# A change to a kernel

A Trainium2 kernel in raw Bass. Each change is traced through the code before it is run; then its result is given, and at the end why.

## The inputs

From the reference program:

~~~python
kernel_name = 'mk_metaformer_d2_conv_nhwc512_r4_a82363'
~~~

The reference program's inputs, by name, type and shape:

~~~text
x: float32 [16, 16, 16, 128]
L0_conv_Wq: float32 [128, 64]
L0_conv_bq: float32 [64]
L0_conv_Wk: float32 [128, 64]
L0_conv_bk: float32 [64]
L0_conv_Wv: float32 [128, 64]
L0_conv_bv: float32 [64]
L0_conv_Wr: float32 [64, 128]
L0_conv_br: float32 [128]
L0_ffn_Wg: float32 [128, 8]
L0_ffn_W1: float32 [8, 128, 512]
L0_ffn_b1: float32 [8, 512]
L0_ffn_W2: float32 [8, 512, 128]
L0_ffn_b2: float32 [8, 128]
L1_conv_kernel: float32 [3, 3, 16, 128]
L1_conv_bias: float32 [128]
L1_ffn_W1: float32 [512, 128]
L1_ffn_b1: float32 [512]
L1_ffn_W2: float32 [512, 512]
L1_ffn_b2: float32 [512]
L1_ffn_W3: float32 [128, 512]
L1_ffn_b3: float32 [128]
~~~

## The kernel

This version passes the check below. Parts that the changes do not touch are left out, as marked.

~~~python
from contextlib import ExitStack
import concourse.bass as bass
from concourse import mybir
F32 = mybir.dt.float32
F16 = mybir.dt.float16
BF16 = mybir.dt.bfloat16
ACT = mybir.ActivationFunctionType
ALU = mybir.AluOpType
AX = mybir.AxisListType
B, HW, C = 16, 16, 128
NPOS = HW * HW
TOK = B * NPOS
TILE = 512
IPT = TILE // NPOS
NT = TOK // TILE
PAIRS = NT // 2
QT = TILE // 128
DIM = 64
NE, HID = 8, 512
MC = HID // 128
TAPS = 9
PAD = HW + 2
STEPS = NPOS - 1
DT = 1.0 / STEPS
SUM = 4 * B
FULL = 6 * B
SCALE_V = 2.0 ** 8
SCALE_Y = 2.0 ** 18
SCALE_U = 2.0 ** 16
COEF = (DT / 2, DT, DT / 6)
COEF_OF = (0, 0, 1, 2)
LN_CONV, LN_TOK = 1e-6, 1e-5
GROUPS = NT * NE
SPG = 2
# ... lines 35 to 43 stand in the diff
S_STAT = S_TAIL + 1
S_CONV = S_STAT + 2 * NT
S_OUT = S_CONV + 2 * B
CONV_START = 4
CONV_PER_SLOT = (2, 2, 3, 3, 2, 2, 3, 2, 2, 2, 2, 2)
OGB = 4
OG = B // OGB
S_PLAIN = S_OUT + OG
# ... lines 52 to 54 left out
def build(nc, scores, x, wkq, wv, wr, bkq, bv, br, wg, w1, b1, w2, b2, ck, cb, r1, r2, r3, r3n, rb1, rb2, rb3, ident,
          iota, sel_e, out):
    ctx = ExitStack()
    with ctx:
        def sb(name, shape, dt=F32):
            return ctx.enter_context(nc.sbuf_tensor(name, shape, dt))
        def sem(name):
            return ctx.enter_context(nc.semaphore(name))
        X = sb("X", [128, TOK])
        N = sb("N", [128, TOK])
        ONES = sb("ONES", [128, 128])
        ID = sb("ID", [128, 128])
        D4 = sb("D4", [128, 4, TILE])
        SQ4 = sb("SQ4", [128, 4, TILE])
# ... lines 69 to 75 left out
        KQ = D
        V = sb("V", [DIM, 2, TILE])
# ... lines 78 to 96 left out
        W1HL, W2HL = sb("W1HL", [128, 2 * NE * HID], F16), sb("W2HL", [128, 2 * NE * HID], F16)
# ... lines 98 to 100 left out
        B1 = sb("B1", [128, NE * MC])
        B2 = sb("B2", [128, NE])
        B1E, B2E = sb("B1E", [128, MC]), sb("B2E", [128, 1])
# ... lines 104 to 108 left out
        G16 = G[:, 0:2048].bitcast(F16).rearrange("p (h m n) -> p h m n", h=2, m=MC)
# ... lines 110 to 115 left out
        NHL = sb("NHL", [128, TOK])
        W1F = NHL[:, :]
        NH = NHL[:, 0:TOK // 2].bitcast(F16)
        NL = NHL[:, TOK // 2:TOK].bitcast(F16)
# ... lines 120 to 122 left out
        NPF, NPH, NPL = (a.rearrange("p (y x) -> p y x", y=PAD) for a in
                         (G[:, 0:PADDED], G[:, PADDED:3 * PADDED // 2].bitcast(F16),
                          G[:, 3 * PADDED // 2:2 * PADDED].bitcast(F16)))
        CKH, CKL = sb("CKH", [128, TAPS * 128], F16), sb("CKL", [128, TAPS * 128], F16)
        PNH, PNL = sb("PNH", [128, PT], F16), sb("PNL", [128, PT], F16)
# ... lines 128 to 130 left out
        PGH = SQ[:, 0, :].bitcast(F16)[:, 0:2 * MC * PT].rearrange("p (a n) -> p a n", a=2)
        PGL = SQ[:, 1, :].bitcast(F16)[:, 0:2 * MC * PT].rearrange("p (a n) -> p a n", a=2)
        PACC = SD[:, 0, :].rearrange("p (e n) -> p e n", e=NE)
        PMO = sb("PMO", [128, PT])
        RH2, RL2 = sb("RH2", [128, MC, MC, 128], F16), sb("RL2", [128, MC, MC, 128], F16)
        RH3, RL3 = sb("RH3", [128, MC, 128], F16), sb("RL3", [128, MC, 128], F16)
        RHU = sb("RHU", [128, 3, MC, MC, 128], F16)
        RLU = sb("RLU", [128, 3, MC, MC, 128], F16)
        IDU, IDV = sb("IDU", [128, 128], BF16), sb("IDV", [128, 128], BF16)
        RB1, RB2 = sb("RB1", [128, MC]), sb("RB2", [128, MC])
        RB3, RB3D = sb("RB3", [128, 1]), sb("RB3D", [128, 1])
        G0 = sb("G0", [128, MC])
        CW = sb("CW", [128, MC, B])
        CI = sb("CI", [128, 4, MC, 2, B], F16)
# ... lines 145 to 150 stand in the diff
        Y = sb("Y", [128, B])
        YB = sb("YB", [128, B])
        UNSCALE = sb("UNSCALE", [128, B])
        HA, HB = sb("HA", [128, MC, 2, B], F16), sb("HB", [128, MC, 2, B], F16)
        HSS = sb("HSS", [128, MC, 2, B], F16)
        XIN = N[:, :].rearrange("p (t q c) -> p t q c", t=NT, q=QT)
        YS = N[:, :].rearrange("p (b s) -> p b s", b=B)
# ... lines 158 to 164 stand in the diff
        x_tr, x_c = sem("x_tr"), sem("x_c")
        ln_mean, ln_dev, ln_sq, ln_var, ln_log, ln_sd, ln_out = (
            sem("ln_" + k) for k in ("mean", "dev", "sq", "var", "log", "sd", "out"))
        at_pk, at_pv, at_kq, at_v, at_mk, at_mv, at_exp = (sem("at_" + k) for k in ("pk", "pv", "kq", "v", "mk", "mv", "exp"))
        at_tr, at_tk, at_prod, at_rp, at_gd, at_gds = (sem("at_" + k) for k in ("tr", "tk", "prod", "rp", "gd", "gds"))
        at_o, at_ot, at_y, at_x = (sem("at_" + k) for k in ("o", "ot", "y", "x"))
        g_l, g_v, g_e, g_ss, g_st, g_stc, g_sc = (sem("g_" + k) for k in ("l", "v", "e", "ss", "st", "stc", "sc"))
        pm_n, pm_s, pm_h, pm_g, pm_hi, pm_lo, pm_w, pm_e, pm_x, pm_ln, cv_p = (
# ... lines 173 to 186 stand in the diff
            return bass.ts(2 * i + par, TILE)
        SMALL = [(WKQ[:, :], wkq), (WV[:, :], wv), (WR[:, :], wr), (BKQ[:, :], bkq),
                 (BV[:, :], bv), (BR[:, :], br), (WG[:, :], wg), (B1[:, :], b1), (B2[:, :], b2),
                 (CB[:, :], cb), (IOTA[:, :], iota), (SELE[:, :, :], sel_e)]
        ODE = [(RB1[:, :], rb1), (RB2[:, :], rb2), (RB3[:, :], rb3), (R1K[:, :], r1), (R2F, r2), (R3F, r3), (R3N, r3n)]
        flat_w, quarters = "p e m n -> p (e m n)", "p (q n) -> p q n"
        def quarter(q):
            parts = [(W1H.rearrange(flat_w), W1L.rearrange(flat_w), W1F, SCALE_M),
                     (W2H.rearrange(flat_w), W2L.rearrange(flat_w), W2F, SCALE_M),
                     (RH2[:].rearrange(flat_w), RL2[:].rearrange(flat_w), R2F, SCALE_V),
                     (RH3[:].rearrange("p m n -> p (m n)"), RL3[:].rearrange("p m n -> p (m n)"), R3F, DT / 6 * SCALE_Y),
                     (CKH[:, :], CKL[:, :], CK[:, :, :].rearrange("p t n -> p (t n)"), SCALE_C)]
            return [(*(a.rearrange(quarters, q=4)[:, bass.ds(q, 1)] for a in p[:3]), p[3]) for p in parts]
        def fused_quarter(q):
            return [(*(a[:, c, bass.ds(q, 1)].rearrange("p k m n -> p k (m n)") for a in (RHU, RLU)),
                     W13F[:, bass.ds(q, 1)], SCALE_U * COEF[c]) for c in range(3)]
# ... lines 203 to 209 left out
        def count(s, j, layer, h):
            return 16 * s + 4 * j + 2 * layer + h + 1
# ... lines 212 to 220 left out
        def moe_round(step, expert, i, late=True):
            def beside(slot):
                if late:
# ... lines 224 to 227 left out
        def moe_tail(step, expert):
            step(S_TAIL, False, lambda slot: expert(GROUPS - 1, slot + SLOTS))
        @block.sync
        def _(sp):
            sp.dma_start(ID[:, :], ident).then_inc(id_in, 16)
            for t in range(NT):
                sp.dma_start(XIN[:, t], x[t * TILE:(t + 1) * TILE, :].rearrange("(q p) c -> p q c", p=128)).then_inc(x_in[t], 16)
            for dst, src in SMALL:
                sp.dma_start(dst, src).then_inc(w_in, 16)
            for dst, src in ODE:
                sp.dma_start(dst, src).then_inc(rk_in, 16)
# ... lines 239 to 260 left out
        def _(gp):
            nc.gpsimd.memset(CK[:, :, :], 0.0).then_inc(ck_zero, 1)
            g = nc.gpsimd
            gp.wait_ge(rk_in, 16 * len(ODE))
            gp.wait_ge(mw_in, 32)
            gp.wait_ge(ck_in, 16 * 8)
            for q in range(4):
                for hi, _lo, src, scale in quarter(q):
                    t = g.tensor_scalar(hi, src, scale, None, ALU.mult)
# ... lines 270 to 281 stand in the diff
            def gelu_low(i, m):
                gp.wait_ge(mo_f, MC * i + m + 1)
                g.tensor_tensor(GL[:, m], GF[:, m % 2], GH[:, m], ALU.subtract).then_inc(mo_lo, 1)
            def add(i):
                gp.wait_ge(mo_y, PIECES * (i + 1))
                tok = bass.ts(i // NE if isinstance(i, int) else gp.snap(i // NE), TILE)
                g.tensor_tensor(X[:, tok], X[:, tok], TMP, ALU.add).then_inc(mo_x, 1)
# ... lines 289 to 314 stand in the diff
                g.tensor_tensor(X[:, tok], X[:, tok], TMPC, ALU.add).then_inc(cv_x, 1)
            gp.wait_ge(cv_x, B)
# ... lines 317 to 325 stand in the diff
        @block.tensor
        def _(pe):
            mm = nc.tensor.matmul
            def layer_norm(p, beside):
                def mean(t):
                    mm(PS[t][:, :], ONES[:, :], X[:, bass.ts(t, TILE)], start=True, stop=True).then_inc(ln_mean, 1)
                for t in range(NT // 2):
                    mean(t)
                for t in range(NT):
                    pe.wait_ge(ln_sq, NT * p + t + 1)
                    mm(PS[t][:, :], ONES[:, :], SQ4[:, t % 4], start=True, stop=True).then_inc(ln_var, 1)
# ... lines 337 to 341 left out
            for t in range(NT):
# ... lines 343 to 345 left out
                for q in range(QT):
                    tr = nc.tensor.transpose(PA[t % 2][:, bass.ts(q, 128)], XIN[:, t, q], ID[:, :])
# ... lines 348 to 350 left out
            def fuse(half):
                if half == 0:
                    pe.wait_ge(rk_in, 16 * len(ODE))
                    pe.wait_ge(ln_log, NT // 2)
                    for k in range(MC):
                        t = mm(PS[k][:, :], R3N[:, bass.ts(k, 128)], R1K[:, :], start=True, stop=True)
# ... lines 357 to 359 left out
            def project(i):
                for par in range(2):
                    mm(PS[4 + par][:, :], WKQ[:, :], N[:, tile(i, par)], start=True, stop=True).then_inc(at_pk, 1)
                for par in range(2):
                    mm(PS[6 + par][0:DIM, :], WV[:, :], N[:, tile(i, par)], start=True, stop=True).then_inc(at_pv, 1)
            def attention_round(i, nxt=True):
                for par in range(2):
                    pe.wait_ge(at_exp, 2 * i + par + 1)
                    for q in range(QT):
                        t = nc.tensor.transpose(PA[par][:, bass.ts(q, 128)], KQ[:, par, bass.ts(q, 128)], ID[:, :])
# ... lines 370 to 372 left out
                for par in range(2):
                    pe.wait_ge(at_tk, 2 * i + par + 1)
                    for b in range(IPT):
                        for h in range(2):
                            t = mm(PB[par][0:DIM, bass.ts(b, DIM)], TK[:, par, 2 * b + h, 0:DIM],
                                   TK[:, par, 2 * b + h, DIM:128], start=(h == 0), stop=(h == 1))
                    t.then_inc(at_gd, 1)
                for par in range(2):
                    pe.wait_ge(at_gds, 2 * i + par + 1)
                    for b in range(IPT):
                        t = mm(PA[par][:, bass.ts(b, NPOS)], GD[:, par, b], V[:, par, bass.ts(b, NPOS)],
                               start=True, stop=True)
                    t.then_inc(at_o, 1)
                for par in range(2):
                    pe.wait_ge(at_ot, 2 * i + par + 1)
                    mm(PB[par][:, :], WR[:, :], OT[:, par], start=True, stop=True).then_inc(at_y, 1)
# ... lines 389 to 395 left out
            def logits(half):
                if half == 0:
                    pe.wait_ge(w_lo, 4)
                    pe.wait_ge(ln_log, NT + NT // 2)
                    for m in range(MC):
                        t = mm(PS[1][:, m:m + 1], R1K[:, bass.ts(m, 128)], RB3[:, :], start=(m == 0), stop=(m == MC - 1))
                    t.then_inc(rk_g0, 1)
                for t in range(NT // 2 * half, NT // 2 * (half + 1)):
                    pe.wait_ge(ln_out, NT + t + 1)
                    for n in range(QT * t, QT * (t + 1)):
                        r = mm(PS[0][:, bass.ts(n, NE)], N[:, bass.ts(n, 128)], WG[:, :], start=True, stop=True)
# ... lines 407 to 409 left out
            def turn(half):
                for b in range(B):
                    t = nc.tensor.transpose(PS[4 + b // 4][0:NE, bass.ts(b % 4, 128)], GP[:, 2 * b + half], ID[:, :])
                    if b % 4 == 3:
                        t.then_inc(g_st, 1)
            pe.wait_ge(g_ss, 1)
            turn(0)
            pe.wait_ge(g_stc, 4)
            for e in range(NE):
                t = mm(PS[3][:, bass.ts(e, PT)], SELE[:, e], STC[:, :], start=True, stop=True)
# ... lines 420 to 422 left out
            def down(e):
                pe.wait_ge(pm_lo, e + 1)
                acc = PS[2][:, bass.ts(e, PT)]
                for m in range(MC):
                    c = bass.ts(m, PT)
                    mm(acc, W2H[:, e, m], PGH[:, e % 2, c], start=(m == 0), stop=False)
                    mm(acc, W2L[:, e, m], PGH[:, e % 2, c], start=False, stop=False)
                    t = mm(acc, W2H[:, e, m], PGL[:, e % 2, c], start=False, stop=(m == MC - 1))
                t.then_inc(pm_w, 1)
            for e in range(NE):
                if e >= 2:
                    pe.wait_ge(pm_g, e - 1)
                for m in range(MC):
                    h = PS[e % 2][:, bass.ts(m, PT)]
                    mm(h, W1H[:, e, m], PNH[:, :], start=True, stop=False)
                    mm(h, W1L[:, e, m], PNH[:, :], start=False, stop=False)
                    t = mm(h, W1H[:, e, m], PNL[:, :], start=False, stop=True)
# ... lines 440 to 446 left out
            mm(PA[0][:, 0:PT], ONES[:, :], XP[:, :], start=True, stop=True).then_inc(ln_mean, 1)
            pe.wait_ge(ln_sq, 2 * NT + 1)
            mm(PB[0][:, 0:PT], ONES[:, :], SQ[:, 0, 0:PT], start=True, stop=True).then_inc(ln_var, 1)
            pe.wait_ge(ck_in, 16 * 8)
            pe.wait_ge(pm_ln, 1)
            for n in range(SUB):
                y, x_ = n // 2, n % 2
                t = mm(PA[1][:, 0:B], CK[:, 3 * (y + 1) + x_ + 1], corners(PMO[:, :])[:, :, y, x_],
# ... lines 455 to 457 left out
            mm(PA[0][:, 0:B], ONES[:, :], X1[:, :], start=True, stop=True).then_inc(ln_mean, 1)
            pe.wait_ge(ln_sq, 2 * NT + 2)
            mm(PB[0][:, 0:B], ONES[:, :], SQ[:, 0, 0:B], start=True, stop=True).then_inc(ln_var, 1)
            pe.wait_ge(rk_y, 1)
            for m in range(MC):
                t = mm(PS[3][:, bass.ts(m, B)], R1K[:, bass.ts(m, 128)], Y[:, :], start=(m == 0), stop=(m == MC - 1))
            t.then_inc(rk_u0, 1)
            PP, PK = (PS[0:2], PS[2:4]), PS[4]
            W = 2 * 2 * B
# ... lines 467 to 473 stand in the diff
                        for k in ks:
                            mm(out[m // 2][:, 2 * B * (m % 2):2 * B * (m % 2) + B], lo[:, k, m], src[:, k, 0],
                               start=False, stop=False)
                def high(ks, ms, stop):
                    for m in ms:
                        for k in ks:
                            t = mm(out[m // 2][:, bass.ts(m % 2, 2 * B)], hi[:, k, m], src[:, k], start=False,
                                   stop=(stop and m % 2 == 1 and k == 3))
                    return t
                pe.wait_ge(rk_hi, count(s, j, lay, 0))
                low((0, 1), range(MC))
# ... lines 485 to 491 stand in the diff
                pe.wait_ge(rk_lo, count(s, j, lay, 1))
                high((2, 3), (0, 1), True).then_inc(rk_p, 1)
                high((1,), (3,), False)
# ... lines 495 to 506 stand in the diff
                    pe.wait_ge(mo_y, PIECES * g)
                for lay, m, k in PE_ORDER[slot] if slot < SLOTS else ():
                    if lay == 0:
                        if k == 0 and m >= 2:
                            pe.wait_ge(mo_f, MC * g + m - 1)
                        w = (W1L if k == 1 else W1H)
                        v = (NL if k == 2 else NH)[:, bass.ts(g // NE, TILE)]
# ... lines 514 to 523 left out
                    t = mm(out[:, :], w, v, start=start, stop=stop)
                    if k == 2 and lay == 0:
                        t.then_inc(mo_h, 1)
                    elif stop:
                        t.then_inc(mo_acc, 1)
            def keep_clock():
                mm(PS[7][:, :], CKH[:, 0:128], CKL[:, 0:TILE], start=True, stop=True)
            def statistics(t, slot):
                if 4 <= slot < 11 or slot == SLOTS - 1:
                    keep_clock()
                if slot < 4:
                    r = mm(PS[5][:, bass.ts(slot, 128)], ONES[:, :], X[:, bass.ds(t * TILE + 128 * slot, 128)],
# ... lines 536 to 539 left out
                if 0 <= q < 4:
                    if q == 0:
                        pe.wait_ge(st_sq, t + 1)
                    r = mm(PS[6][:, bass.ts(q, 128)], ONES[:, :], SQ[:, 0, bass.ts(q, 128)], start=True, stop=True)
                    if q == 3:
                        r.then_inc(st_var, 1)
            def conv(t, slot):
# ... lines 547 to 550 left out
                for n in range(begin, begin + CONV_PER_SLOT[c]) if c >= 0 else ():
# ... lines 552 to 556 left out
                        pe.wait_ge(cn_l, t + 1)
                    r = mm(PS[5][:, 0:NPOS], (CKL if k == 1 else CKH)[:, bass.ts(tap, 128)],
                           (NPL if k == 2 else NPH)[:, dy:dy + HW, dx:dx + HW], start=(n == 0), stop=(n == 3 * TAPS - 1))
                    if n == 3 * TAPS - 1:
                        r.then_inc(cv_p2, 1)
            def step(s, first, beside=lambda slot: None, r=0):
                for j in range(4):
# ... lines 564 to 588 stand in the diff
            pe.wait_ge(n_lo, 1)
            pe.wait_ge(g_sc, 8)
            step(0, True)
            moe_round(step, expert, -1, late=False)
            with pe.Fori(0, GROUPS - 1) as i:
                moe_round(step, expert, i)
            moe_tail(step, expert)
# ... lines 596 to 600 left out
            with pe.Fori(0, B) as t:
                for r in range(2):
                    step(S_CONV + 2 * t + r, False, lambda slot, t=t: conv(t, slot), r)
            def give(i, slot):
                keep_clock()
                q = slot - 2
                if 0 <= q < OGB:
                    if q == 0:
                        pe.wait_ge(o_s, i + 1)
                    r = nc.tensor.transpose(PS[5][:, bass.ts(q, 128)], FIRST_SUM[:, q], ID[:, :])
                    if q == OGB - 1:
                        r.then_inc(o_tr, 1)
                if slot == 7:
                    pe.wait_ge(o_c, i + 1)
            with pe.Fori(0, OG) as i:
                step(S_OUT + i, False, lambda slot, i=i: give(i, slot))
# ... lines 617 to 624 stand in the diff
                    t = nc.tensor.transpose(PS[i][:, bass.ts(q, 128)], second_sum(i)[:, q], ID[:, :])
                t.then_inc(o_tr, 1)
        @block.scalar
        def _(act):
            A = nc.scalar.activation
            def layer_norm(p, eps):
                for i in range(NT // 4):
# ... lines 632 to 701 left out
            for e in range(NE):
# ... lines 703 to 705 left out
                for m in range(MC):
                    c = bass.ts(m, PT)
                    t = A(PGF[:, e % 2, c], PS[e % 2][:, c], ACT.Gelu, bias=B1[:, MC * e + m:MC * e + m + 1], scale=1.0 / SCALE_M)
# ... lines 709 to 721 left out
            def expert(g, slot):
                first = isinstance(g, int) and g == 0
                if slot in ACT_ORDER:
                    m, full = ACT_ORDER[slot]
# ... lines 726 to 728 left out
                    else:
                        act.wait_ge(mo_h, MC * g + m + 1)
                        if m == 0:
                            act.wait_ge(b1e, g + 1)
                            if not first:
                                act.wait_ge(mo_acc, g)
                    A(GF[:, m % 2] if full else GH[:, m], PS[5 + m % 2][:, :], ACT.Gelu,
                      bias=B1E[:, m:m + 1], scale=1.0 / SCALE_M).then_inc(mo_f if full else mo_hi, 1)
            def statistics(t, slot):
                if slot == 10:
                    act.wait_ge(st_dev, t + 1)
                    A(SQ[:, 0], DD[:, bass.ts(t, TILE)], ACT.Square).then_inc(st_sq, 1)
                if slot == 14:
                    act.wait_ge(st_var, t + 1)
                    nc.scalar.copy(LV[:, bass.ts(t, TILE)], PS[6][:, :]).then_inc(cn_v, 1)
# ... lines 744 to 752 left out
            def step(s, first, beside=lambda slot: None, r=0):
                for j in range(4):
                    for lay, hi, scale in ((0, HA, SCALE_U), (1, HB, SCALE_V)):
                        for h in range(2):
                            act.wait_ge(rk_r, count(s, j, lay, h))
                            src, full = (PSUM[:, 2 * lay + h, c:c + 2 * B].rearrange("p (m b) -> p m b", m=2) for c in (SUM, FULL))
                            A(hi[:, 2 * h:2 * h + 2, 0], src, ACT.Tanh, scale=1.0 / scale).then_inc(rk_hi, 1)
                            A(full, src, ACT.Tanh, scale=1.0 / scale).then_inc(rk_f, 1)
                        beside(8 * r + 2 * j + lay)
            act.wait_ge(w_lo, 4)
            step(0, True)
            moe_round(step, expert, -1, late=False)
# ... lines 765 to 775 left out
            with act.Fori(0, B) as t:
                for r in range(2):
                    step(S_CONV + 2 * t + r, False, lambda slot, t=t: conv(t, slot), r)
# ... lines 779 to 782 left out
            with act.Fori(0, OG) as i:
                step(S_OUT + i, False, lambda slot, i=i: give(i, slot))
            with act.Fori(S_PLAIN, STEPS) as s:
# ... lines 786 to 790 left out
        def _(dve):
            v = nc.vector
            TT, TS, STT = v.tensor_tensor, v.tensor_scalar, v.scalar_tensor_tensor
            def layer_norm(p):
                for i in range(NT // 4):
                    for k in range(4):
                        dve.wait_ge(ln_mean, NT * p + 4 * i + k + 1)
                        TT(D4[:, k], X[:, bass.ts(4 * i + k, TILE)], PS[4 * i + k][:, :], ALU.subtract).then_inc(ln_dev, 1)
                    for k in range(4):
                        dve.wait_ge(ln_sd, NT * p + 4 * i + k + 1)
                        TT(N[:, bass.ts(4 * i + k, TILE)], D4[:, k], SQ4[:, k], ALU.mult).then_inc(ln_out, 1)
# ... lines 802 to 808 left out
            def maxima(i, which):
                src, done, at_m = ((KQ, at_kq, at_mk), (V, at_v, at_mv))[which]
                for par in range(2):
                    dve.wait_ge(done, 2 * i + par + 1)
                    v.tensor_reduce(NM[:, par, bass.ts(which, IPT)], src[0:DIM, par].rearrange("p (b n) -> p b n", b=IPT),
                                    AX.X, ALU.max, negate=True).then_inc(at_m, 1)
            def attention_round(i, nxt=True):
                if nxt:
                    maxima(i + 1, 0)
                for par in range(2):
                    dve.wait_ge(at_rp, 2 * i + par + 1)
                    dve.wait_ge(at_gd, 2 * i + par + 1)
                    for b in range(IPT):
                        t = TS(GD[:, par, b, 0:DIM], PB[par][0:DIM, bass.ts(b, DIM)], RP[:, par, b:b + 1], None, ALU.mult)
                    t.then_inc(at_gds, 1)
                for hi, lo, src, scale in fused_quarter(i):
                    t = TS(hi, src, scale, None, ALU.mult)
# ... lines 826 to 834 left out
            def residual(i):
                for par in range(2):
                    dve.wait_ge(at_y, 2 * i + par + 1)
                    STT(X[:, tile(i, par)], PB[par][:, :], BR[:, :], X[:, tile(i, par)], ALU.add, ALU.add).then_inc(at_x, 1)
            def low_halves(i):
                dve.wait_ge(w_hi, i + 1)
                for hi, lo, src, scale in quarter(i):
                    STT(lo, src, scale, hi, ALU.mult, ALU.subtract)
                dve.wait_ge(u_hi, i + 1)
                for hi, lo, src, scale in fused_quarter(i):
                    t = STT(lo, src, scale, hi, ALU.mult, ALU.subtract)
                t.then_inc(w_lo, 1)
            def reciprocals(i):
                for par in range(2):
                    dve.wait_ge(at_exp, 2 * i + par + 1)
                    TT(RP[:, par], SE[:, par, 0:IPT], SE[:, par, IPT:2 * IPT], ALU.mult).then_inc(at_prod, 1)
# ... lines 851 to 855 left out
            reciprocals(0)
            dve.wait_ge(w13_out, MC)
            with dve.Fori(0, PAIRS - 1) as i:
                attention_round(i)
            attention_round(PAIRS - 1, False)
            dve.wait_ge(at_x, NT)
# ... lines 862 to 884 stand in the diff
                ins.then_inc(g_v, 1)
                dve.wait_ge(g_v, links[0])
            ALL = [128, NT * QT, NE]
            def wide(k):
                return GR[:, k].unsqueeze(2).to_broadcast(ALL)
            IO = IOTA[:, :].unsqueeze(1).to_broadcast(ALL)
# ... lines 891 to 893 left out
            link(TT(GA[:, :, :], LOGITS, wide(0), ALU.subtract))
            dve.wait_ge(g_e, 1)
            link(v.tensor_reduce(GR[:, 1], GP[:, :, :], AX.X, ALU.add))
            link(v.reciprocal(GR[:, 1], GR[:, 1]))
            link(TT(GP[:, :, :], GP[:, :, :], wide(1), ALU.mult))
            link(v.tensor_reduce(GR[:, 2], GP[:, :, :], AX.X, ALU.max))
            link(TT(GA[:, :, :], GP[:, :, :], wide(2), ALU.is_lt))
            link(STT(GA[:, :, :], GA[:, :, :], float(NE), IO, ALU.mult, ALU.add))
            link(v.tensor_reduce(GR[:, 3], GA[:, :, :], AX.X, ALU.min))
            link(TT(GO[:, :, :], IO, wide(3), ALU.is_equal))
            link(STT(GQ[:, :, :], GO[:, :, :], -2.0, GP[:, :, :], ALU.mult, ALU.add))
            link(v.tensor_reduce(GR[:, 4], GQ[:, :, :], AX.X, ALU.max))
            link(TT(GA[:, :, :], GQ[:, :, :], wide(4), ALU.is_lt))
            link(STT(GA[:, :, :], GA[:, :, :], float(NE), IO, ALU.mult, ALU.add))
            link(v.tensor_reduce(GR[:, 5], GA[:, :, :], AX.X, ALU.min))
            link(TT(GQ[:, :, :], IO, wide(5), ALU.is_equal))
            link(TT(GO[:, :, :], GO[:, :, :], GQ[:, :, :], ALU.add))
            link(STT(GR[:, 6], GR[:, 2], 1e-6, GR[:, 4], ALU.add, ALU.add))
            link(v.reciprocal(GR[:, 6], GR[:, 6]))
            link(TS(GR[:, 6], GR[:, 6], 1.0 / SCALE_M, None, ALU.mult))
            link(TT(GP[:, :, :], GP[:, :, :], GO[:, :, :], ALU.mult))
            TT(GP[:, :, :], GP[:, :, :], wide(6), ALU.mult).then_inc(g_ss, 1)
# ... lines 916 to 921 stand in the diff
                    dve.wait_ge(pm_w, e - 1)
# ... lines 923 to 928 stand in the diff
            dve.wait_ge(pm_e, 1)
            dve.wait_ge(pm_s, 1)
            TT(PACC, PACC, PS[3][:, :].rearrange("p (e n) -> p e n", e=NE), ALU.mult).then_inc(pm_e, 1)
            dve.wait_ge(pm_e, 2)
            v.tensor_reduce(PMO[:, :], PACC.rearrange("p e n -> p n e"), AX.X, ALU.add).then_inc(pm_e, 1)
            dve.wait_ge(pm_e, 3)
            TT(corners(XP[:, :]), corner(X[:, :]), corners(PMO[:, :]), ALU.add).then_inc(pm_x, 1)
            for n, (width, src, out) in enumerate(((PT, XP, PMO), (B, X1, Y))):
                dve.wait_ge(ln_mean, 2 * NT + n + 1)
                dve.wait_ge(pm_x, n + 1)
                TT(D[:, 0, 0:width], src[:, :], PA[0][:, 0:width], ALU.subtract).then_inc(ln_dev, 1)
                dve.wait_ge(ln_sd, 2 * NT + n + 1)
                TT(out[:, :], D[:, 0, 0:width], SD[:, 0, 0:width], ALU.mult).then_inc(pm_ln if n == 0 else rk_y, 1)
                if n == 0:
                    dve.wait_ge(cv_p, 1)
                    STT(X1[:, :], PA[1][:, 0:B], CB[:, :], corners(XP[:, :])[:, :, 0, 0], ALU.add, ALU.add).then_inc(pm_x, 1)
            dve.wait_ge(rk_y, 1)
            TS(YB[:, :], Y[:, :], SCALE_Y, None, ALU.mult)
            dve.wait_ge(rk_u0, 1)
            TT(US[:, :].rearrange("p (m b) -> p m b", m=MC), PS[3][:, 0:MC * B].rearrange("p (m b) -> p m b", m=MC),
               RB1[:, :].unsqueeze(2).to_broadcast([128, MC, B]), ALU.add).then_inc(rk_us, 1)
            dve.wait_ge(rk_us, 14)
            US3 = US[:, :].rearrange("p (m b) -> p m b", m=MC)
            v.tensor_copy(AI[:, :, 0], US3).then_inc(rk_us, 1)
            dve.wait_ge(rk_us, 15)
            TT(AI[:, :, 1], US3, AI[:, :, 0], ALU.subtract).then_inc(rk_ai, 1)
            BOTH = PSUM[:, 0:2, SUM:SUM + 2 * B]
            FULLB = PSUM[:, 2:4, FULL:FULL + 2 * B]
            def quad(a):
                if len(a.shape) == 2:
                    return a.rearrange("p (h m b) -> p h m b", h=2, m=2)
                if a.shape[1] == 2:
# ... lines 961 to 967 stand in the diff
                    dve.wait_ge(mo_f, MC * g + MC)
                    v.tensor_copy(B1E[:, :], B1[:, bass.ts((g + 1) % NE, MC)]).then_inc(b1e, 1)
                h = slot - ACC_SLOT
                if 0 <= h < PIECES:
                    if h == 0:
                        dve.wait_ge(b2e, g + 1)
                        dve.wait_ge(mo_acc, g + 1)
                        dve.wait_ge(sc_in, 16 * g + 16)
                    c = bass.ts(h, TILE // PIECES)
                    STT(TMP[:, c], PS[7][:, c], B2E[:, :], SC[:, c], ALU.add, ALU.mult).then_inc(mo_y, 1)
                if slot == SCALE_SLOT and not last:
                    dve.wait_ge(mo_y, PIECES * (g + 1))
                    dve.wait_ge(mo_x, g + 1)
                    v.tensor_copy(B2E[:, :], B2[:, bass.ds((g + 1) % NE, 1)]).then_inc(b2e, 1)
            def statistics(t, slot):
                if slot in (3, 4, 7, 9):
# ... lines 984 to 986 left out
                    tok = bass.ds(t * TILE + 128 * q, 128)
                    r = TT(DD[:, tok], X[:, tok], PS[5][:, bass.ts(q, 128)], ALU.subtract)
                    if q == 3:
                        r.then_inc(st_dev, 1)
            def conv(t, slot):
                if slot in (1, 2):
# ... lines 993 to 996 left out
                    src = [a.rearrange("p (y x) -> p y x", y=8) for a in
                           (DD[:, bass.ds(t * NPOS + 128 * q, 128)], SD[:, 0, bass.ts(q, 128)])]
                    r = TT(NPF[:, 1 + y:9 + y, 1:HW + 1], src[0], src[1], ALU.mult)
                    if q == 1:
                        r.then_inc(cn_f, 1)
            def summed_low():
                TT(quad(HSS[:, :, 1]), quad(SF), quad(HSS[:, :, 0]), ALU.subtract).then_inc(rk_hs, 1)
# ... lines 1004 to 1010 stand in the diff
                        for h in range(2):
                            bank = PSUM[:, 2 * lay + h]
                            dve.wait_ge(rk_p, count(s, j, lay, h))
# ... lines 1014 to 1022 stand in the diff
                        for h in range(2):
                            dve.wait_ge(rk_f, count(s, j, lay, h))
                            full = PSUM[:, 2 * lay + h, FULL:FULL + 2 * B].rearrange("p (m b) -> p m b", m=2)
                            sl = slice(2 * h, 2 * h + 2)
                            TT(hi[:, sl, 1], full, hi[:, sl, 0], ALU.subtract).then_inc(rk_lo, 1)
# ... lines 1028 to 1056 stand in the diff
            with dve.Fori(0, GROUPS - 1) as i:
                moe_round(step, expert, i)
            moe_tail(step, expert)
            with dve.Fori(0, NT) as t:
                for r in range(2):
                    step(S_STAT + 2 * t + r, False, lambda slot, t=t: statistics(t, slot), r)
            with dve.Fori(0, B) as t:
                for r in range(2):
                    step(S_CONV + 2 * t + r, False, lambda slot, t=t: conv(t, slot), r)
            with dve.Fori(S_OUT, STEPS) as s:
                step(s, False)
# ... lines 1068 to 1073 stand in the diff
                TT(second_sum(i), half_images(X, i, 1), half_images(N, i, 1), ALU.add).then_inc(o_s, 1)
def kernel(**inputs):
    import numpy as np
    import concourse.bacc as bacc
    from concourse.bass_utils import run_bass_kernel_spmd
    f = {k: np.asarray(a) for k, a in inputs.items()}
    t = np.ascontiguousarray
# ... lines 1081 to 1110 left out
    scores = nc.dram_tensor("scores", (GROUPS, TILE), F32).ap()
# ... lines 1112 to 1114 left out
~~~

## The check

Each version is built for the chip and then run in the instruction-level simulator with its race detector on. The run must end, and the outputs must be finite and agree with the reference within bounds. A version can fail by a data race, a semaphore race, a deadlock, NaN or inf, wrong values, a read of memory that it has not written, or a refusal by the build. The simulator fills memory that was never written with NaN and refuses most reads of bytes that still belong to an earlier tile.

## Change 1, to the kernel above

~~~diff
--- before.py
+++ after.py
@@ -35,9 +35,9 @@
 SLOTS = 8 * SPG
 SCALE_M = 2.0 ** 8
 PRODUCTS = [(layer, m, k) for layer in range(2) for m in range(MC) for k in range(3)]
-PER_SLOT = (1, 2, 2, 1, 1, 1, 2, 2, 2, 1, 2, 1, 1, 1, 2, 2)
+PER_SLOT = (0, 2, 2, 1, 2, 1, 2, 1, 2, 2, 2, 1, 2, 1, 2, 1)
 PE_ORDER = [PRODUCTS[sum(PER_SLOT[:n]):sum(PER_SLOT[:n + 1])] for n in range(SLOTS)]
-ACT_ORDER = {1: (0, False), 2: (0, True), 3: (1, False), 4: (1, True), 6: (2, False), 7: (2, True), 8: (3, False),
+ACT_ORDER = {2: (0, False), 3: (0, True), 4: (1, False), 5: (1, True), 6: (2, False), 7: (2, True), 8: (3, False),
              9: (3, True)}
 BIAS_SLOT, ACC_SLOT, PIECES, SCALE_SLOT = 12, SLOTS + 1, 4, SLOTS + 7
 S_TAIL = 1 + SPG * GROUPS
@@ -145,6 +145,7 @@
         R1K = sb("R1K", [128, HID])
         UI = sb("UI", [128, MC, 2, B], F16)
         AI = sb("AI", [128, MC, 2, B], F16)
+        UT = sb("UT", [128, MC, 2, B], F16)
         US = sb("US", [128, MC * B])
         VS = sb("VS", [128, MC * B])
         FS = sb("FS", [128, MC * B])
@@ -158,7 +159,7 @@
         PSUM = ctx.enter_context(nc.psum_tensor("PSUM", [128, 8, 512], F32))
         PS = [PSUM[:, i] for i in range(8)]
         PA, PB = PS[0:2], PS[2:4]
-        AF, SF = PS[4][:, MC * B:2 * MC * B], PS[4][:, 2 * MC * B:3 * MC * B]
+        SF = PS[4][:, 2 * MC * B:3 * MC * B]
         id_in, w_in, rk_in, mw_in, ck_in = (sem(k) for k in ("id_in", "w_in", "rk_in", "mw_in", "ck_in"))
         x_in = [sem(f"x_in{t}") for t in range(NT)]
         ck_zero, consts, w_hi, u_hi, w_lo = (sem(k) for k in ("ck_zero", "consts", "w_hi", "u_hi", "w_lo"))
@@ -173,14 +174,14 @@
             sem("pm_" + k) for k in ("n", "s", "h", "g", "hi", "lo", "w", "e", "x", "ln", "conv"))
         n_hi, n_lo, st_out, sc_in = (sem(k) for k in ("n_hi", "n_lo", "st_out", "sc_in"))
         mo_h, mo_hi, mo_f, mo_lo, mo_acc, mo_y, mo_x = (sem("mo_" + k) for k in ("h", "hi", "f", "lo", "acc", "y", "x"))
-        b1e, b2e = sem("b1e"), sem("b2e")
+        b1e, b2e, b2s = sem("b1e"), sem("b2e"), sem("b2s")
         st_mean, st_dev, st_sq, st_var = (sem("st_" + k) for k in ("mean", "dev", "sq", "var"))
         cn_v, cn_s, cn_f, cn_h, cn_l, np_zero = (sem(k) for k in ("cn_v", "cn_s", "cn_f", "cn_h", "cn_l", "np_zero"))
         cv_p2, cv_y, cv_x = sem("cv_p2"), sem("cv_y"), sem("cv_x")
         rk_13, w13_out, rk_g0, rk_us = sem("rk_13"), sem("w13_out"), sem("rk_g0"), sem("rk_us")
         rk_p, rk_r, rk_hi, rk_f, rk_lo = (sem("rk_" + k) for k in ("p", "r", "hi", "f", "lo"))
         rk_u0, rk_ai, rk_uh, rk_u = (sem("rk_" + k) for k in ("u0", "ai", "uh", "u"))
-        rk_s, rk_hs, rk_k, rk_y, rk_ys = (sem("rk_" + k) for k in ("s", "hs", "k", "y", "ys"))
+        rk_s, rk_hs, rk_k, rk_yd, rk_y, rk_ys = (sem("rk_" + k) for k in ("s", "hs", "k", "yd", "y", "ys"))
         o_s, o_tr, o_c, o_out = (sem("o_" + k) for k in ("s", "tr", "c", "out"))
         block = ctx.enter_context(nc.Block())
         def tile(i, par):
@@ -270,12 +271,18 @@
                 t.then_inc(w_hi, 1)
             gp.wait_ge(ln_out, 2 * NT)
             gp.wait_ge(w_lo, 4)
+            gp.wait_ge(g_ss, 1)
             g.tensor_copy(NH, N[:, :]).then_inc(n_hi, 1)
             gp.wait_ge(n_hi, 1)
-            g.tensor_tensor(NL, N[:, :], NH, ALU.subtract).then_inc(n_lo, 1)
+            for t in range(NT):
+                r = g.tensor_tensor(NL[:, bass.ts(t, TILE)], N[:, bass.ts(t, TILE)], NH[:, bass.ts(t, TILE)], ALU.subtract)
+            r.then_inc(n_lo, 1)
             gp.wait_ge(rk_y, 1)
             gp.wait_ge(n_lo, 1)
             nc.gpsimd.tensor_copy(YS[:, :, 0], Y[:, :]).then_inc(rk_ys, 1)
+            def base_low(s):
+                gp.wait_ge(rk_u, 4 * s + 3)
+                g.tensor_tensor(AI[:, :, 1], VS[:, :].rearrange("p (m b) -> p m b", m=MC), AI[:, :, 0], ALU.subtract).then_inc(rk_ai, 1)
             def store(s):
                 gp.wait_ge(rk_y, s + 1)
                 g.tensor_tensor(YS[:, :, bass.ds(s, 1)], YB[:, :].unsqueeze(2), UNSCALE[:, :].unsqueeze(2), ALU.mult).then_inc(rk_ys, 1)
@@ -289,26 +296,32 @@
             def moe_round(i, late=True):
                 s = SPG * (i + 1) + 1
                 gelu_low(i + 1, 0)
+                base_low(s)
                 if late:
                     add(i)
                 gelu_low(i + 1, 1)
                 store(s)
                 gelu_low(i + 1, 2)
                 gelu_low(i + 1, 3)
+                base_low(s + 1)
                 store(s + 1)
+            base_low(0)
             moe_round(-1, False)
             with gp.Fori(0, GROUPS - 1) as i:
                 moe_round(i)
+            base_low(S_TAIL)
             add(GROUPS - 1)
             store(S_TAIL)
             g.memset(NPH, 0.0).then_inc(np_zero, 1)
             g.memset(NPL, 0.0).then_inc(np_zero, 1)
             with gp.Fori(S_STAT, S_CONV) as s:
+                base_low(s)
                 store(s)
             with gp.Fori(0, B) as t:
                 gp.wait_ge(cn_h, t + 1)
                 g.tensor_tensor(inside(NPL), inside(NPF), inside(NPH), ALU.subtract).then_inc(cn_l, 1)
                 for r in range(2):
+                    base_low(S_CONV + 2 * t + r)
                     store(S_CONV + 2 * t + r)
                 gp.wait_ge(cv_y, t + 1)
                 tok = bass.ts(t, NPOS)
@@ -317,9 +330,11 @@
             gp.wait_ge(rk_ys, S_CONV)
             with gp.Fori(0, OG) as i:
                 g.tensor_tensor(FIRST_SUM, half_images(X, i, 0), half_images(N, i, 0), ALU.add).then_inc(o_s, 1)
+                base_low(S_OUT + i)
                 store(S_OUT + i)
                 gp.wait_ge(o_tr, i + 1)
             with gp.Fori(S_PLAIN, STEPS) as s:
+                base_low(s)
                 store(s)
             gp.wait_ge(rk_y, STEPS + 1)
             g.tensor_tensor(YS[:, :, STEPS], YB[:, :], UNSCALE[:, :], ALU.mult).then_inc(rk_ys, 1)
@@ -467,7 +482,7 @@
             def inject(lay, ident, what, start):
                 for h in range(2):
                     mm(PP[lay][h][:, 0:W], ident[:, :], what[:, 2 * h:2 * h + 2], start=start, stop=False)
-            def layer(s, j, lay, hi, lo, src, late):
+            def layer(s, j, lay, hi, lo, src):
                 out = PP[1 - lay]
                 def low(ks, ms):
                     for m in ms:
@@ -485,7 +500,6 @@
                 pe.wait_ge(rk_hi, count(s, j, lay, 1))
                 low((2, 3), (0, 1))
                 low((2,), (2,))
-                late()
                 pe.wait_ge(rk_lo, count(s, j, lay, 0))
                 high((0, 1), (0, 1, 2), False)
                 high((0,), (3,), False)
@@ -495,12 +509,13 @@
                 low((3,), (2,))
                 low((2, 3), (3,))
                 high((2, 3), (2, 3), True).then_inc(rk_p, 1)
-            def state_product(part):
+            def state_high():
                 for k in range(MC):
-                    t = mm(PK[:, 0:B], (RL3 if part == 1 else RH3)[:, k], HSS[:, k, part // 2],
-                           start=(part == 0 and k == 0), stop=(part == 2 and k == MC - 1))
-                if part == 2:
-                    t.then_inc(rk_k, 1)
+                    mm(PK[:, 0:2 * B], RH3[:, k], HSS[:, k], start=(k == 0), stop=False)
+            def state_low():
+                for k in range(MC):
+                    t = mm(PK[:, 0:B], RL3[:, k], HSS[:, k, 0], start=False, stop=(k == MC - 1))
+                t.then_inc(rk_k, 1)
             def expert(g, slot):
                 first = isinstance(g, int) and g == 0
                 if slot == SLOTS // 2 and not first:
@@ -564,25 +579,24 @@
                     if j or not first:
                         pe.wait_ge(rk_s, 4 * s + j)
                     inject(1, IDV, CI[:, 3], True)
-                    if j == 2 and not first:
-                        state_product(1)
                     beside(8 * r + 2 * j)
-                    layer(s, j, 0, RH2, RL2, HA, lambda: None)
+                    layer(s, j, 0, RH2, RL2, HA)
                     if j == 1 and not first:
                         pe.wait_ge(rk_hs, s)
-                        state_product(0)
+                        state_high()
                     if j == 2 and not first:
-                        state_product(2)
+                        state_low()
                     beside(8 * r + 2 * j + 1)
-                    pe.wait_ge(rk_u, 4 * s + j + 1)
-                    inject(0, IDU, CI[:, COEF_OF[j]], True)
                     if j < 3:
+                        pe.wait_ge(rk_u, 4 * s + j + 1)
+                        inject(0, IDU, CI[:, COEF_OF[j]], True)
                         inject(0, IDU, UI, False)
-                    def late(j=j):
-                        if j == 3:
-                            pe.wait_ge(rk_ai, s + 2)
-                            inject(0, IDU, AI, False)
-                    layer(s, j, 1, RHU[:, COEF_OF[j]], RLU[:, COEF_OF[j]], HB, late)
+                    else:
+                        pe.wait_ge(rk_ai, s + 2)
+                        inject(0, IDU, AI, True)
+                        pe.wait_ge(rk_u, 4 * s + 4)
+                        inject(0, IDU, UT, False)
+                    layer(s, j, 1, RHU[:, COEF_OF[j]], RLU[:, COEF_OF[j]], HB)
             pe.wait_ge(rk_ai, 1)
             for h in range(2):
                 mm(PP[0][h][:, 0:W], IDU[:, :], AI[:, 2 * h:2 * h + 2], start=True, stop=True).then_inc(rk_p, 1)
@@ -617,8 +631,8 @@
             with pe.Fori(S_PLAIN, STEPS) as s:
                 step(s, False, lambda slot: keep_clock())
             pe.wait_ge(rk_hs, STEPS)
-            for part in range(3):
-                state_product(part)
+            state_high()
+            state_low()
             for i in range(OG):
                 pe.wait_ge(o_s, OG + i + 1)
                 for q in range(OGB):
@@ -862,23 +876,26 @@
             layer_norm(1)
             dve.wait_ge(rk_g0, 1)
             dve.wait_ge(rk_in, 16 * len(ODE))
-            TS(IDU[:, :], ID[:, :], SCALE_U, None, ALU.mult)
-            TS(IDV[:, :], ID[:, :], SCALE_V, None, ALU.mult)
-            v.tensor_copy(B1E[:, :], B1[:, 0:MC]).then_inc(b1e, 1)
-            TS(B2[:, :], B2[:, :], SCALE_M, None, ALU.mult)
-            v.memset(UNSCALE[:, :], 1.0 / SCALE_Y)
-            TS(RB3D[:, :], RB3[:, :], DT * SCALE_Y, None, ALU.mult)
             v.tensor_copy(G0[:, :], PS[1][:, 0:MC]).then_inc(rk_us, 1)
-            dve.wait_ge(rk_us, 1)
-            v.tensor_copy(B2E[:, :], B2[:, 0:1]).then_inc(b2e, 1)
-            for n in range(4):
+            def identities():
+                dve.wait_ge(rk_us, 1)
+                TS(IDU[:, :], ID[:, :], SCALE_U, None, ALU.mult)
+                TS(IDV[:, :], ID[:, :], SCALE_V, None, ALU.mult)
+                v.tensor_copy(B1E[:, :], B1[:, 0:MC]).then_inc(b1e, 1)
+                TS(B2[:, :], B2[:, :], SCALE_M, None, ALU.mult)
+                v.memset(UNSCALE[:, :], 1.0 / SCALE_Y)
+                TS(RB3D[:, :], RB3[:, :], DT * SCALE_Y, None, ALU.mult).then_inc(b2s, 1)
+                dve.wait_ge(b2s, 1)
+                v.tensor_copy(B2E[:, :], B2[:, 0:1]).then_inc(b2e, 1)
+            def constant(i):
+                n = (0, 1, 3, 2)[i]
                 src = (G0 if n < 3 else RB2)[:, :].unsqueeze(2).to_broadcast([128, MC, B])
                 TS(CW[:, :, :], src, COEF[n] if n < 3 else 1.0, None, ALU.mult).then_inc(rk_us, 1)
-                dve.wait_ge(rk_us, 2 + 3 * n)
+                dve.wait_ge(rk_us, 2 + 3 * i)
                 v.tensor_copy(CI[:, n, :, 0], CW[:, :, :]).then_inc(rk_us, 1)
-                dve.wait_ge(rk_us, 3 + 3 * n)
+                dve.wait_ge(rk_us, 3 + 3 * i)
                 TT(CI[:, n, :, 1], CW[:, :, :], CI[:, n, :, 0], ALU.subtract).then_inc(rk_us, 1)
-                dve.wait_ge(rk_us, 4 + 3 * n)
+                dve.wait_ge(rk_us, 4 + 3 * i)
             links = [0]
             def link(ins):
                 links[0] += 1
@@ -916,6 +933,7 @@
             v.tensor_copy(corners(PNH[:, :]), corner(N[:, :])).then_inc(pm_n, 1)
             dve.wait_ge(pm_n, 1)
             TT(corners(PNL[:, :]), corner(N[:, :]), corners(PNH[:, :]), ALU.subtract).then_inc(pm_n, 1)
+            identities()
             for e in range(NE):
                 dve.wait_ge(pm_g, e + 1)
                 if e >= 2:
@@ -923,6 +941,8 @@
                 v.tensor_copy(PGH[:, e % 2], PGF[:, e % 2]).then_inc(pm_hi, 1)
                 dve.wait_ge(pm_hi, e + 1)
                 TT(PGL[:, e % 2], PGF[:, e % 2], PGH[:, e % 2], ALU.subtract).then_inc(pm_lo, 1)
+                if 3 <= e < 7:
+                    constant(e - 3)
             dve.wait_ge(pm_w, NE)
             TT(PACC, PS[2][:, :].rearrange("p (e n) -> p e n", e=NE), B2[:, :].unsqueeze(2).to_broadcast([128, NE, PT]),
                ALU.add).then_inc(pm_e, 1)
@@ -961,7 +981,7 @@
                     return a.rearrange("p h (m b) -> p h m b", m=2)
                 return a.rearrange("p (h m) b -> p h m b", h=2)
             def two(a):
-                return a[:, :].rearrange("p (h n) -> p h n", h=2)
+                return a.rearrange("p (h n) -> p h n", h=2)
             def expert(g, slot):
                 last = isinstance(g, int) and g == GROUPS - 1
                 if slot == BIAS_SLOT and not last:
@@ -1004,7 +1024,10 @@
             def state(s):
                 dve.wait_ge(rk_k, s)
                 dve.wait_ge(rk_ys, s)
-                STT(YB[:, :], PS[4][:, 0:B], RB3D[:, :], YB[:, :], ALU.add, ALU.add).then_inc(rk_y, 1)
+                STT(YB[:, :], PS[4][:, 0:B], RB3D[:, :], YB[:, :], ALU.add, ALU.add).then_inc(rk_yd, 1)
+            def state_end(s):
+                dve.wait_ge(rk_yd, s)
+                TT(YB[:, :], PS[4][:, B:2 * B], YB[:, :], ALU.add).then_inc(rk_y, 1)
             def step(s, first, beside=lambda slot: None, r=0):
                 for j in range(4):
                     for lay, hi in ((0, HA), (1, HB)):
@@ -1014,9 +1037,6 @@
                             v.tensor_reduce(bank[:, SUM:SUM + 2 * B].rearrange("p (m b) -> p m b", m=2),
                                             bank[:, 0:4 * B].rearrange("p (m c b) -> p m b c", m=2, c=2),
                                             AX.X, ALU.add).then_inc(rk_r, 1)
-                        if lay == 1 and j == 3:
-                            dve.wait_ge(rk_u, 4 * s + 4)
-                            TT(quad(AI[:, :, 1]), quad(AF), quad(AI[:, :, 0]), ALU.subtract).then_inc(rk_ai, 1)
                         if lay == 0 and j == 0 and not first:
                             dve.wait_ge(rk_s, 4 * s)
                             summed_low()
@@ -1028,29 +1048,36 @@
                         if lay == 0:
                             if j == 0:
                                 TS(quad(UI[:, :, 0]), quad(BOTH), 1.0 / SCALE_U, None, ALU.mult).then_inc(rk_uh, 1)
-                                TS(two(VS), BOTH, -1.0 / 3.0 / SCALE_U, None, ALU.mult)
-                                dve.wait_ge(rk_uh, s + 1)
+                                STT(two(VS[:, :]), BOTH, -1.0 / 3.0 / SCALE_U, two(CW[:, :, :].rearrange("p m b -> p (m b)")), ALU.mult, ALU.add)
+                                dve.wait_ge(rk_uh, 2 * s + 1)
                                 STT(quad(UI[:, :, 1]), quad(BOTH), 1.0 / SCALE_U, quad(UI[:, :, 0]), ALU.mult,
                                     ALU.subtract).then_inc(rk_u, 1)
-                            elif j < 3:
-                                dve.wait_ge(rk_u, 4 * s + j)
-                                STT(two(VS), BOTH, j / 3.0 / SCALE_U, two(VS), ALU.mult, ALU.add).then_inc(rk_u, 1)
+                            elif j == 1:
+                                dve.wait_ge(rk_u, 4 * s + 1)
+                                STT(two(VS[:, :]), BOTH, 1.0 / 3.0 / SCALE_U, two(VS[:, :]), ALU.mult, ALU.add).then_inc(rk_u, 1)
+                            elif j == 2:
+                                dve.wait_ge(rk_u, 4 * s + 2)
+                                STT(quad(AI[:, :, 0]), quad(BOTH), 2.0 / 3.0 / SCALE_U, quad(VS[:, :]), ALU.mult, ALU.add)
+                                STT(two(VS[:, :]), BOTH, 2.0 / 3.0 / SCALE_U, two(VS[:, :]), ALU.mult, ALU.add).then_inc(rk_u, 1)
                             else:
-                                dve.wait_ge(rk_u, 4 * s + 3)
-                                STT(quad(AI[:, :, 0]), quad(BOTH), 1.0 / 3.0 / SCALE_U, quad(VS[:, :]), ALU.mult, ALU.add)
-                                STT(two(AF), BOTH, 1.0 / 3.0 / SCALE_U, two(VS), ALU.mult, ALU.add).then_inc(rk_u, 1)
+                                TS(quad(UT[:, :, 0]), quad(BOTH), 1.0 / 3.0 / SCALE_U, None, ALU.mult).then_inc(rk_uh, 1)
+                                dve.wait_ge(rk_uh, 2 * s + 2)
+                                STT(quad(UT[:, :, 1]), quad(BOTH), 1.0 / 3.0 / SCALE_U, quad(UT[:, :, 0]), ALU.mult,
+                                    ALU.subtract).then_inc(rk_u, 1)
                         else:
+                            if j == 2 and not first:
+                                state(s)
                             if j == 0:
-                                v.tensor_copy(two(FS), FULLB).then_inc(rk_s, 1)
+                                v.tensor_copy(two(FS[:, :]), FULLB).then_inc(rk_s, 1)
                             elif j < 3:
                                 dve.wait_ge(rk_s, 4 * s + j)
-                                STT(two(FS), FULLB, 2.0, two(FS), ALU.mult, ALU.add).then_inc(rk_s, 1)
+                                STT(two(FS[:, :]), FULLB, 2.0, two(FS[:, :]), ALU.mult, ALU.add).then_inc(rk_s, 1)
                             else:
                                 dve.wait_ge(rk_s, 4 * s + 3)
                                 TT(quad(HSS[:, :, 0]), quad(FULLB), quad(FS[:, :]), ALU.add)
-                                TT(two(SF), FULLB, two(FS), ALU.add).then_inc(rk_s, 1)
+                                TT(two(SF), FULLB, two(FS[:, :]), ALU.add).then_inc(rk_s, 1)
                             if j == 2 and not first:
-                                state(s)
+                                state_end(s)
                         beside(8 * r + 2 * j + lay)
             step(0, True)
             moe_round(step, expert, -1, late=False)
@@ -1068,6 +1095,7 @@
             dve.wait_ge(rk_s, 4 * STEPS)
             summed_low()
             state(STEPS)
+            state_end(STEPS)
             dve.wait_ge(cv_x, B)
             dve.wait_ge(rk_ys, STEPS + 1)
             for i in range(OG):
~~~

### Trace

1. The hunks in order.
- Constants: `PER_SLOT` and `ACT_ORDER` re-spread the expert products and Gelus over 16 slots.
- Buffers: `UT` is added (1 KiB/4 per partition or less); the `AF` view of bank 4 goes.
- Semaphores: `b2s` and `rk_yd` are added.
- Pool: waits `g_ss`, splits the `NL` subtraction by tile, and gains `base_low` (reads `VS`, `AI[..0]`; writes `AI[..1]`; `rk_ai`) at each step.
- PE: `late` goes; `state_high`/`state_low` write `PK` columns 0:32 of bank 4; at j = 3 `AI` then `UT` are injected into banks 0 and 1.
- DVE set-up: `identities`, `constant` (order 0, 1, 3, 2), and their new places.
- DVE step: `CW` folded into `VS`; `AI[..0]` at j = 2; `UT` at j = 3; `state_end`; `two` takes APs.

2. Slot tables. The new `PER_SLOT` has 16 entries summing to 24. The products per slot are: 1: 0,1; 2: 2,3; 3: 4; 4: 5,6; 5: 7; 6: 8,9; 7: 10; 8: 11,12; and so on to 15: 23. `mo_h` for m = 0..3 (products 2, 5, 8, 11) falls in slots 2, 4, 6, 8, exactly where ACT takes the high Gelu. Product 6 (slot 4) needs `mo_f` of m = 0, which ACT gives in slot 3; product 9 (slot 6) needs m = 1, given in slot 5. The accumulator products start at product 12, slot 8, where `if slot == SLOTS // 2` guards bank 7. Closed.

3. Could Pool deadlock? `base_low(s)` waits `rk_u` 4s+3, given by DVE at j = 2, layer 0 (slot 4). In `moe_round` it follows `gelu_low(.,0)`, met by ACT slot 3. `add(i)` needs `mo_y` from slots 1 to 4. `gelu_low(.,3)` needs ACT slot 9, and `base_low(s + 1)` is needed only before slot 15's layer. `rk_ai` starts at 1 from DVE; `base_low(0)` makes 2, and PE waits `s + 2` = 2 at step 0. For step s it is s+2. Steps 1 to 2·GROUPS are covered by the rounds, then tail, statistics, conv, output and plain steps each have one call. The conv slot lines for `cn_h` and `cv_y` are left out, so their exact slots are not settled here; no printed line shows a cycle.

4. Set-up counts. `rk_us`: `G0` copy gives 1; `constant(0)` gives 2, 3, 4; `constant(3)` gives 11, 12, 13; `US` 14; `AI` 15. The waits 14 and 15 still fit. `b2s` 1 follows the `RB3D` instruction, later in the DVE's FIFO than the `B2` scaling, before `B2E` is copied. `IDU`, `IDV` and `CI` are complete before `rk_ai` 1, the first PE wait ahead of their use. `constant(3)` uses n = 2, so `CW` ends as `G0`·DT/6, the constant that the removed j = 3 injection supplied. Closed.

5. Arithmetic of the step. `VS` sums −1/3 U + `CW`, +1/3 A1, +2/3 A2; `UT` is 1/3 A3 in two halves. `AI` + `UT` therefore equals the old `CI[2]` + `AI`. `rk_uh` is 2s+1 at j = 0 and 2s+2 at j = 3, as waited. Each new DVE instruction has a single PSUM tensor input (`BOTH` or `PS[4]`), so the one-PSUM-input rule holds. At j = 2 `AI[..0]` is written ahead of the `VS` instruction that increments `rk_u`, so Pool sees both under DVE's strict FIFO. Before DVE overwrites them in step s+1, Pool's read is covered through `rk_ai`, the PE injection, and `rk_p`. Closed.

6. State products. `state_high` writes `PK[:, 0:32]`, first with start; `state_low` adds to columns 0:16. `SF` is at 128:192, so there is no byte overlap. `rk_hs` precedes PE's first write of bank 4, and `rk_k` precedes DVE's reads. `state` makes `rk_yd` s, `state_end` waits s and makes `rk_y` s+1, which `store(s)` waits for. The next DVE write of `SF` comes at j = 3, after `rk_k`. The final `state_high()`, `state_low()`, `state(STEPS)`, `state_end(STEPS)` continue the counts. Closed.

7. Does the j = 3 injection still respect banks 0 and 1? DVE at j = 3, layer 0, gives both `rk_lo` increments, and only afterwards runs `TS(quad(UT[:, :, 0]), quad(BOTH), ...)` and the second `STT(quad(UT[:, :, 1]), quad(BOTH), ...)`. `BOTH` is `PSUM[:, 0:2, SUM:SUM + 2 * B]`: banks 0 and 1, columns 64:96, all partitions.

PE at the same j runs `layer(s, 3, 0, ...)`, whose last wait is `rk_lo`, count(s,3,0,1). It writes banks 2 and 3. Then comes slot 2j+1, then `pe.wait_ge(rk_ai, s + 2)` and `inject(0, IDU, AI, True)`, which writes `PP[0][h][:, 0:W]`: banks 0 and 1, columns 0:64.

8. What does `rk_ai` s+2 prove? It is raised by `base_low(s)` after `rk_u` 4s+3, which DVE gives at j = 2. With s = 0: `rk_u` reaches 3 at j = 2, Pool raises `rk_ai` to 2, and the PE wait is met before DVE has touched `UT` at j = 3. `rk_u` 4, raised by the last DVE read of `BOTH`, is awaited only after the `AI` injection, by `pe.wait_ge(rk_u, 4 * s + 4)`. The other link, `rk_lo`, precedes the `UT` reads on DVE. Step 0 has no side work on PE that could add an order. For s = 1 the numbers are 7, 3 and 8, with the same gap; at s = STEPS−1 it is the same again.

9. Was that order present before? The removed lines placed `pe.wait_ge(rk_u, 4 * s + j + 1)` ahead of every injection, j = 3 included. For j < 3 the new code keeps it. Only j = 3 loses it.

10. Do disjoint columns make it harmless? The Trainium skill's PSUM page states that a TensorE write and a VectorE read of one bank and quadrant at the same time raise a collision, disjoint columns included, with wrong data for the reader; it asks for a guard by bank. Both accesses cover all four quadrants. So this is an unordered PE write and DVE read of banks 0 and 1. Whether they overlap in a given run depends on timing: after `rk_lo` PE has a short run of narrow matmuls, while DVE has two instructions with a semaphore wait between them. The pair recurs at every step.

11. Remaining places. The tiled `NL` subtraction has its increment on the last piece, and each Pool core does its pieces in turn. `two` has every printed call site changed to an AP. `UT` has its first write before `rk_u` 4, awaited before its injection. The waits removed with the DVE `AI[..1]` instruction are replaced by Pool's own `rk_u` wait.

12. Weighing: the counts, constants and state products hold. The `AI` injection at j = 3 runs ahead of the `rk_u` wait that kept PE off the banks DVE still reads. That is met first in step 0. The forecast is a PSUM bank conflict between PE's write and DVE's `BOTH` reads; the doubt is whether the detector reports an unordered pair on disjoint columns.

Verdict before the run: it fails with a data race (chance of passing: 22 in 100).

### Result

The version failed with a data race.

~~~text
PsumBankConflict: PSUM bank conflict (core 0): PE WRITE(PSUM) and the earlier DVE READ(PSUM) both use PSUM bank 0, partitions 0-31, and nothing orders them: the earlier instruction is DVE instruction #247 and engine PE is only synchronized with DVE instructions through #246.
Prior Instruction I-7396 : DVE TensorScalarPtr out=[dt.float16@UT_set:[[128, 128], [32, 4], [1, 16]]] in=[dt.float32@PSUM_set+64:[[4096, 128], [512, 2], [1, 32]], 0.000005086263020833333] op0=AluOpType.mult reverse0=False op1=AluOpType.bypass reverse1=False apply_transpose=False is_tensor_scalar_addr=False is_scalar_tensor_tensor=False is_tensor_tensor_scan=False negate_second_output=False  update:S[rk_uh]++1
Current Instruction I-1207 :  PE Matmult wait:S[rk_ai]>=2 out=[dt.float32@PSUM_set:[[4096, 128], [1, 64]]] in=[dt.float16@AI_set:[[128, 128], [1, 64]], dt.bfloat16@IDU_set:[[128, 128], [1, 128]]] start_tensor_calc=True stop_tensor_calc=False tile_size=(128, 128) tile_position=(0, 0) 
~~~

## Trying a fix

Step 8 found it, at step 0: I-1207 is the `AI` injection, released by `rk_ai` 2; I-7396, DVE #247, is the first `UT` instruction, while PE knows DVE only through #246. The repair awaits `rk_u` 4s+4 before the first bank write.

~~~diff
--- before.py
+++ after.py
@@ -594,6 +594,6 @@
                     else:
                         pe.wait_ge(rk_ai, s + 2)
+                        pe.wait_ge(rk_u, 4 * s + 4)
                         inject(0, IDU, AI, True)
-                        pe.wait_ge(rk_u, 4 * s + 4)
                         inject(0, IDU, UT, False)
                     layer(s, j, 1, RHU[:, COEF_OF[j]], RLU[:, COEF_OF[j]], HB)
~~~

The awaited increment belongs to the last DVE read of `BOTH`, so both `UT` reads precede PE's writes to banks 0 and 1. That increment needs nothing from PE after the wait, so no cycle appears, and no count changes. For j < 3 the wait already comes first, and `rk_s` guards banks 2 and 3. The remaining risk is a later fault hidden by this early stop, above all in left-out expert or convolution lines. Chance of passing: 85 in 100.

The patched version passed the check.

The run confirms that awaiting `rk_u` 4s + 4 before the first write removes the conflict, and no second fault showed in the check; the patched version was not run on a chip. The patch cures the fault with no more order than the bank rule asks. It gives up any overlap of the `AI` injection with DVE's `UT` instructions. The printed injections show no other place to mend.

## Why change 1 failed

The deciding rule, from the Trainium skill's PSUM page, guards PSUM by bank and quadrant, not by column. Before the change, the `rk_u` 4s + j + 1 wait ahead of each injection into banks 0 and 1 in `step` kept PE's writes behind DVE's reads of `BOTH`.

On a chip (not run) the skill page says an overlap raises `PSUM_COLLISION` and mostly gives the reader wrong data. The accesses are unordered; whether they overlap depends on timing.

The trace in hindsight. Steps 7 to 10 decided it and hold. The doubt in step 12, whether an unordered pair on disjoint columns is reported, is settled: it is.

Step 3 left the conv slots open because their lines are left out. The patched version, which differs from the failing one only in the moved wait, shows that nothing there, nor in the counts of steps 2 to 6, fails the check.

To carry over. When a change moves or splits a PSUM access or its wait, check that every access by another engine to the same bank and quadrant, read or write and even at other columns, is still ordered before or after it.
